# Softmax of the fused cross-attention kernel moved from TensorE transposes in PSUM to 32×32 VectorE transposes in SBUF, with a new attention layout, visit order and slot plan

A Trainium2 kernel in Tile, reviewed for correctness before it was run.

## The reference

~~~python
import numpy as np
import jax
import jax.numpy as jnp
def _softmax(x, axis=-1):
    return jax.nn.softmax(x, axis=axis)
def _gelu(x):
    return jax.nn.gelu(x, approximate=True)
def _silu(x):
    return jax.nn.silu(x)
def _sigmoid(x):
    return jax.nn.sigmoid(x)
def _layernorm(x, axis=-1, eps=1e-05):
    m = jnp.mean(x, axis=axis, keepdims=True)
    v = jnp.var(x, axis=axis, keepdims=True)
    return (x - m) / jnp.sqrt(v + eps)
def _scatter_add(tgt, idx, src, axis=0):
    return tgt.at[idx].add(src)
def _segment_sum(src, seg, n):
    return jax.ops.segment_sum(src, seg, n)
kernel_name = 'mk_xattn_seq_d1_seqx_r2_2a8985'
def setup_inputs(seed: int=0):
    np.random.seed(seed)
    _w = jnp.asarray
    def _rec_inputs():
        import jax
        import jax.numpy as jnp
        _rk = jax.random.key(seed)
        x = -0.000125 + 0.9999 * jax.random.normal(jax.random.fold_in(_rk, 1), (8, 1024, 1024), jnp.float32)
        _lenS = 1024 - jax.random.randint(jax.random.fold_in(_rk, 7), (8,), 0, max(1, 1024 // 4) + 1, jnp.int32)
        _lenS2 = 64 - jax.random.randint(jax.random.fold_in(_rk, 8), (8,), 0, max(1, 64 // 4) + 1, jnp.int32)
        _ctx_1024P = jax.random.normal(jax.random.fold_in(_rk, 11), (8, 16, 512), jnp.float32)
        _ctx_1024c = jax.random.dirichlet(jax.random.fold_in(_rk, 511), 0.3 * jnp.ones((16,), jnp.float32), (8, 64))
        _ctx_1024t = jnp.einsum('bsk,bkd->bsd', _ctx_1024c, _ctx_1024P)
        _ctx_1024t = _ctx_1024t * jax.lax.rsqrt(jnp.mean(jnp.square(_ctx_1024t)) + 1e-12) * 0.953939
        ctx_1024 = 4.13588e-05 + 0.999923 * (_ctx_1024t + 0.3 * jax.random.normal(jax.random.fold_in(_rk, 611), (8, 64, 512), jnp.float32))
        return (x, ctx_1024)
    x, ctx_1024 = _rec_inputs()
    def _L0_xattn_setup():
        import jax, jax.numpy as jnp
        import numpy as np
        EPS = 1e-06
        def _rmsnorm(x, w):
            var = jnp.mean(jnp.square(x), axis=-1, keepdims=True)
            return x * jax.lax.rsqrt(var + EPS) * w
        key = jax.random.key(seed)
        ks = jax.random.split(key, 6)
        B, N, M = (4, 2048, 1024)
        d_model, memory_dim = (1024, 512)
        hidden_states = jax.random.normal(ks[0], (B, N, d_model), dtype=jnp.float32)
        memory = jax.random.normal(ks[1], (B, M, memory_dim), dtype=jnp.float32)
        W_mem = jax.random.normal(ks[2], (d_model, memory_dim), dtype=jnp.float32) / np.sqrt(memory_dim)
        W_gate = jax.random.normal(ks[3], (d_model, 2 * d_model), dtype=jnp.float32) / np.sqrt(2 * d_model)
        b_gate = jax.random.normal(ks[4], (d_model,), dtype=jnp.float32) * 0.01
        norm_w = jnp.ones((d_model,), dtype=jnp.float32)
        return {'hidden_states': hidden_states, 'memory': memory, 'W_mem': W_mem, 'W_gate': W_gate, 'b_gate': b_gate, 'norm_w': norm_w}
    _L0_xattn_all = _L0_xattn_setup()
    _L0_xattn_in = {k: v for k, v in _L0_xattn_all.items() if k in ('W_mem', 'W_gate', 'b_gate', 'norm_w')}
    del _L0_xattn_all
    return {'x': x, 'ctx_1024': ctx_1024, 'L0_xattn_W_mem': _L0_xattn_in['W_mem'], 'L0_xattn_W_gate': _L0_xattn_in['W_gate'], 'L0_xattn_b_gate': _L0_xattn_in['b_gate'], 'L0_xattn_norm_w': _L0_xattn_in['norm_w']}
def reference(x, ctx_1024, L0_xattn_W_mem, L0_xattn_W_gate, L0_xattn_b_gate, L0_xattn_norm_w):
    import jax
    import jax.numpy as jnp
    def _L0_xattn_ref(hidden_states, memory, W_mem, W_gate, b_gate, norm_w):
        import jax, jax.numpy as jnp
        import numpy as np
        EPS = 1e-06
        def _rmsnorm(x, w):
            var = jnp.mean(jnp.square(x), axis=-1, keepdims=True)
            return x * jax.lax.rsqrt(var + EPS) * w
        D = hidden_states.shape[-1]
        memory_proj = jnp.einsum('bme,de->bmd', memory, W_mem)
        scores = jnp.einsum('bnd,bmd->bnm', hidden_states, memory_proj) / jnp.sqrt(jnp.float32(D))
        attn = jax.nn.softmax(scores, axis=-1)
        memory_context = jnp.einsum('bnm,bmd->bnd', attn, memory_proj)
        gate_input = jnp.concatenate([hidden_states, memory_context], axis=-1)
        gate = jax.nn.sigmoid(jnp.einsum('bnf,df->bnd', gate_input, W_gate) + b_gate)
        fused = hidden_states + gate * memory_context
        return _rmsnorm(fused, norm_w)
    x = _L0_xattn_ref(x, ctx_1024, L0_xattn_W_mem, L0_xattn_W_gate, L0_xattn_b_gate, L0_xattn_norm_w)
    return x
~~~

## The kernel before

This version passed the check below.

~~~python
from contextlib import ExitStack
import concourse.bass as bass
import concourse.tile as tile
from concourse import mybir
from concourse.masks import make_identity
from concourse._compat import with_exitstack
F32 = mybir.dt.float32
AF = mybir.ActivationFunctionType
ALU = mybir.AluOpType
AX = mybir.AxisListType
PSUM = bass.MemoryType.PSUM
DRAM = bass.MemoryType.DRAM
P = 128
EPS = 1e-06
@with_exitstack
def tile_gated_cross_attention_rmsnorm(
    ctx: ExitStack,
    tc: tile.TileContext,
    x: bass.AP,
    mem: bass.AP,
    w_mem_t: bass.AP,
    w_gate_t: bass.AP,
    b_gate: bass.AP,
    norm_w: bass.AP,
    out: bass.AP,
):
    nc = tc.nc
    B, N, D = x.shape
    M, E = mem.shape[1:]
    QT = 4 * P
    QPB = N // QT
    NQ = B * QPB
    BM = B * M
    KD = D // P
    KE = E // P
    H = 512
    C = 256
    NPAIR = BM // P
    SCALE = 1.0 / float(D) ** 0.5
    Q4 = D // 4
    const = ctx.enter_context(tc.tile_pool(name="const", bufs=1))
    gpool = ctx.enter_context(tc.tile_pool(name="gpool", bufs=7))
    xqpool = ctx.enter_context(tc.tile_pool(name="xqpool", bufs=1))
    apool = ctx.enter_context(tc.tile_pool(name="apool", bufs=1))
    rot = ctx.enter_context(tc.tile_pool(name="rot", bufs=2))
    small = ctx.enter_context(tc.tile_pool(name="small", bufs=1))
    ps = ctx.enter_context(tc.tile_pool(name="ps", bufs=1, space=PSUM))
    ps_ctx = ctx.enter_context(tc.tile_pool(name="ps_ctx", bufs=2, space=PSUM))
    dram = ctx.enter_context(tc.tile_pool(name="dram", bufs=1, space=DRAM))
    pin = tc.keep_in_program_order
    def mm(o, lhsT, rhs, start, stop):
        pin(nc.tensor.matmul(o, lhsT, rhs, start=start, stop=stop, skip_group_check=True))
    def tt(eng, o, a, b, op):
        pin(eng.tensor_tensor(o, a, b, op))
    def load(o, i):
        pin(nc.sync.dma_start(o, i))
    def t4k(pool, shape, tag, name):
        return pool.tile(shape, F32, tag=tag, name=name)
    def rows_by_chunk(w, n):
        return w.rearrange("(p j) f -> p j f", j=n)
    def chunks(t, n):
        return t.rearrange("p s e -> p (s e)").rearrange("p (m j) -> p j m", j=n)
    def bank(tag, shape, name):
        return ps.tile(shape, F32, tag=tag, name=name)
    zeros = t4k(small, [P, C], "junk", "zeros")
    pin(nc.vector.memset(zeros, 0.0))
    pz = bank("af0", [P, C], "pz")
    for _ in range(4):
        mm(pz, zeros[:, :P], zeros, True, True)
    memr = mem.rearrange("b m e -> (b m) e").rearrange("(g p s) e -> g p s e", g=2, p=P)
    memq = [t4k(rot, [P, 2, E], "l2", f"memq{i}") for i in range(2)]
    wm = t4k(xqpool, [P, KE, D], "xq", "wm")
    wmr = w_mem_t.rearrange("(k p) d -> p k d", p=P)
    load(memq[0], memr[0])
    for k in (0, 1):
        load(wm[:, k, :], wmr[:, k, :])
    load(memq[1], memr[1])
    for k in (2, 3):
        load(wm[:, k, :], wmr[:, k, :])
    w2r = rows_by_chunk(w_gate_t[D:, :], KD)
    w2 = []
    for k in range(KD):
        t = t4k(*((gpool, [P, D], "gate") if k < 7 else (apool, [P, D], "s4")), f"w2_{k}")
        load(t, w2r[:, k, :])
        w2.append(t)
    w1 = [const.tile([P, 4, D], F32, name=f"w1_{h}") for h in range(2)]
    for h in range(2):
        load(w1[h], rows_by_chunk(w_gate_t[:D, :], KD)[:, 4 * h : 4 * h + 4, :])
    nw_sb = const.tile([P, D], F32, name="nw_sb")
    load(nw_sb, norm_w.partition_broadcast(P))
    xq = {}
    def load_xq(q):
        b, n0 = q // QPB, (q % QPB) * QT
        xq[q] = t4k(xqpool, [P, 16, Q4], "xq", f"xq{q}")
        src = x[b, n0 : n0 + QT, :].rearrange("(s c) (i e) -> i c s e", c=32, i=4)
        for i in range(4):
            load(xq[q][32 * i : 32 * (i + 1), :, :], src[i])
    R11, R21, R12, R22, T4, T1, T2 = range(7)
    outer_b = {
        o: w1[h][:, :, c * H : (c + 1) * H]
        for o, h, c in ((1, 0, 0), (7, 0, 1), (2, 1, 0), (3, 1, 1))
    }
    t_w2 = [const.tile([P, 4, H], F32, tag=f"t{o}", name=f"t{i}_w2") for i, o in ((1, 6), (2, 4))]
    inner_t = {}
    def w1_place(o):
        if o in (5, 6, 4):
            outer_b[o] = const.tile([P, 4, H], F32, tag=f"t{o}", name=f"t{o}")
        inner_t[o] = const.tile([P, 3, 2, C], F32, tag=f"it{o}", name=f"it{o}")
    def w_op(o, s):
        if s >= T4:
            return inner_t[o][:, s - T4, :, :]
        k, n = {R11: (0, 0), R21: (1, 0), R12: (0, 1), R22: (1, 1)}[s]
        return outer_b[o][:, 2 * k : 2 * k + 2, n * C : (n + 1) * C]
    ident = const.tile([P, P], F32, name="ident")
    make_identity(nc, ident)
    eps_sb = const.tile([P, 1], F32, name="eps_sb")
    nc.gpsimd.memset(eps_sb, EPS)
    mpd = dram.tile([P, KD, BM], F32, name="mpd")
    mgd = dram.tile([2, BM, D], F32, name="mgd")
    memT = [t4k(rot, [P, 2, BM], "u", f"memT{i}") for i in range(2)]
    def transpose_mem(g):
        cols = slice(g * (BM // 2), (g + 1) * (BM // 2))
        for k in range(KE):
            for r in range(2):
                n = 2 * g + r
                pin(
                    nc.tensor.transpose(
                        pt[k][:, n * P : (n + 1) * P], memq[g][:, r, k * P : (k + 1) * P], ident
                    )
                )
            o = memT[k // 2][:, k % 2, cols]
            copy = nc.scalar.copy if (k < 2 if g else k % 2) else nc.vector.tensor_copy
            pin(
                copy(
                    o.rearrange("p (c r) -> p r c", r=2),
                    pt[k][:, cols].rearrange("p (r c) -> p r c", r=2),
                )
            )
    pt = [bank("b", [P, BM], "pt0")]
    pt += [ps_ctx.tile([P, BM], F32, tag="ctx", name=f"pt{k}") for k in (1, 2)]
    pt += [bank("c", [P, BM], "pt3")]
    def outer_sum(o, a, b, k=slice(0, 4)):
        tt(nc.vector, outer_b[o][:, k], outer_b[a][:, k], outer_b[b][:, k], ALU.subtract)
    def inner_sum(eng, o, n):
        s, a, b = ((T1, R12, R11), (T2, R22, T1), (R12, R22, R12), (T4, R21, T2))[n]
        tt(eng, w_op(o, s), w_op(o, a), w_op(o, b), ALU.subtract)
    def inner_sums(eng, o):
        w1_place(o)
        for n in range(4):
            inner_sum(eng, o, n)
    KH = KD // 2
    HM = BM // 2
    mpT = [[t4k(apool, [P, KH, HM], f"a{r + 1}{h + 1}", f"mpT{r}{h}") for h in range(2)] for r in range(2)]
    (m11, m12), (m21, m22) = mpT
    setup_banks = ["af0", "ed0", "af1", "ed1", "b", "ctx", "ctx", "c"]
    setup_next = 0
    def setup_bank(name):
        nonlocal setup_next
        tag = setup_banks[setup_next % 8]
        setup_next += 1
        return (ps_ctx if tag == "ctx" else ps).tile([P, H], F32, tag=tag, name=name)
    def split(t, r):
        return t.rearrange("p k (m j) -> p k j m", j=KD)[:, :, KH * r : KH * (r + 1), :]
    def pm_left(pool, tag, name):
        return t4k(pool, [P, 2, KH, P], tag, name)
    def pm_product(n, l, r, k_first=False):
        pgs = [setup_bank(f"pm{n}_{i}") for i in range(2)]
        if not isinstance(l, tuple):
            l = l[:, 0], l[:, 1]
        order = [(j, k) for j in range(KH) for k in range(2)]
        if k_first:
            order.sort(key=lambda jk: jk[1])
        for j, k in order:
            o = pgs[j // 2][:, (j % 2) * HM : (j % 2 + 1) * HM]
            mm(o, l[k][:, j, :], r[:, k, :], j % 2 == 0 and k == 0, k == 1)
        return pgs
    def pm_sum(o, a, pgs):
        for i in range(2):
            js = slice(2 * i, 2 * i + 2)
            pg = pgs[i].rearrange("p (j n) -> p j n", n=HM)
            tt(nc.vector, o[:, js], a[:, js], pg, ALU.add)
    w11, w12 = (split(wm[:, 2 * k : 2 * k + 2, :], 0) for k in range(2))
    w21, w22 = (split(wm[:, 2 * k : 2 * k + 2, :], 1) for k in range(2))
    e11, e12 = (memT[0][:, :, c * HM : (c + 1) * HM] for c in range(2))
    e21, e22 = (memT[1][:, :, c * HM : (c + 1) * HM] for c in range(2))
    pu = const.tile([P, KH, H], F32, tag="t5", name="pm_t5")[:, :, :HM]
    ps4 = const.tile([P, 3, 2, C], F32, tag="it5", name="pm_it5")[:, :2]
    ps4 = ps4.rearrange("p a k c -> p (a k c)").rearrange("p (k j m) -> p k j m", k=2, j=KH)
    ps1 = pm_left(apool, "s1", "pm_s1")
    ps2 = pm_left(apool, "s2", "pm_s2")
    ps3 = pm_left(small, "mg", "pm_s3")
    in_it7 = const.tile([P, 3, 2, C], F32, tag="it7", name="pm_it7")
    pt1, pt2 = in_it7[:, 0], in_it7[:, 1]
    def pm_dense(o):
        t = const.tile([P, 3, 2, C], F32, tag=f"it{o}", name=f"pm_it{o}")[:, :2]
        return t.rearrange("p a k c -> p (a k c)").rearrange("p (k j m) -> p k j m", k=2, j=KH)
    pw22, pw, pw_b = pm_dense(1), pm_dense(2), pm_dense(3)
    transpose_mem(0)
    pin(nc.gpsimd.tensor_copy(pw[:, 0], w11[:, 1]))
    pin(nc.scalar.copy(pw[:, 1], w12[:, 0]))
    p1 = pm_product(1, (w11[:, 0], pw[:, 0]), e11, True)
    for k in range(2):
        tt(nc.vector, ps1[:, k], w21[:, k], w22[:, k], ALU.add)
    transpose_mem(1)
    pin(nc.scalar.copy(pw_b[:, 0], w12[:, 1]))
    for i in range(2):
        pin(
            nc.scalar.copy(
                pu[:, 2 * i : 2 * i + 2], p1[i].rearrange("p (j n) -> p j n", n=HM)
            )
        )
    for k in range(2):
        pin(nc.scalar.copy(pw22[:, k], w22[:, k]))
    pgs = pm_product(2, (pw[:, 1], pw_b[:, 0]), e21, True)
    tt(nc.vector, pt1, e12, e11, ALU.subtract)
    tt(nc.vector, ps2, ps1, w11, ALU.subtract)
    tt(nc.vector, pt2, e22, pt1, ALU.subtract)
    pm_sum(m11, pu, pgs)
    p5 = pm_product(5, ps1, pt1)
    tt(nc.vector, ps3, w11, w21, ALU.subtract)
    tt(nc.vector, ps4, w12, ps2, ALU.subtract)
    tt(nc.gpsimd, e12, e22, e12, ALU.subtract)
    tt(nc.gpsimd, e21, e21, pt2, ALU.subtract)
    p6 = pm_product(6, ps2, pt2)
    pm_sum(pu, pu, p6)
    pm_sum(m21, pu, p5)
    pgs = pm_product(7, ps3, e12)
    pm_sum(m22, m21, pgs)
    pm_sum(m12, pu, pgs)
    w1_place(5)
    outer_sum(5, 7, 1)
    b11, b12, b21, b22 = (
        [w2[h * KH + k][:, c * H : (c + 1) * H] for k in range(KH)]
        for h in range(2)
        for c in range(2)
    )
    t1, t2 = ([t[:, k, :] for k in range(KH)] for t in t_w2)
    def w2_sum(eng, o, a, b):
        for k in range(KH):
            tt(eng, o[k], a[k], b[k], ALU.subtract)
    w2_sum(nc.gpsimd, t1, b12, b11)
    w2_sum(nc.gpsimd, t2, b22, t1)
    w2_sum(nc.gpsimd, b12, b22, b12)
    inner_sums(nc.gpsimd, 1)
    pgs = pm_product(3, ps4, e22)
    pm_sum(m21, m21, pgs)
    p4 = pm_product(4, pw22, e21)
    A, S, L2, O = {}, {}, {}, {}
    sTs, attns, attnTs, scs, dens, mps, mgs = {}, {}, {}, {}, {}, {}, {}
    def where(q, t=0):
        return q // QPB, (q % QPB) * QT + t * P
    def transpose_x(q, t, half):
        key = q, t // 2, half
        if key not in A:
            A[key] = t4k(
                apool, [P, KH, 2 * P], f"a{t // 2 + 1}{half + 1}", f"a{t // 2 + 1}{half + 1}_{q}"
            )
        r = t % 2
        pin(
            nc.vector.transpose(
                A[key][:, :, r * P : (r + 1) * P],
                chunks(xq[q][:, 4 * t : 4 * t + 4, :], KD)[:, half * KH : (half + 1) * KH],
            )
        )
    def outer_s(q, n):
        a11, a12, a21, a22 = (A.get((q, r, h)) for r in range(2) for h in range(2))
        if n == 3:
            S[q, 3] = a21
            tt(nc.vector, a21, a11, a21, ALU.subtract)
            return
        s = S[q, n] = t4k(apool, [P, KH, 2 * P], f"s{n}", f"s{n}_{q}")
        if n == 1:
            tt(nc.vector, s, a21, a22, ALU.add)
        elif n == 2:
            tt(nc.vector, s, S[q, 1], a11, ALU.subtract)
        else:
            tt(nc.vector, s, a12, S[q, 2], ALU.subtract)
    def left(q, o):
        return {
            1: lambda: A[q, 0, 0],
            2: lambda: A[q, 0, 1],
            3: lambda: S[q, 4],
            4: lambda: A[q, 1, 1],
            5: lambda: S[q, 1],
            6: lambda: S[q, 2],
            7: lambda: S[q, 3],
        }[o]()
    def quarters(l):
        return l[:, 0:2, 0:P], l[:, 2:4, 0:P], l[:, 0:2, P:], l[:, 2:4, P:]
    def inner_s(q, o, part):
        l11, l12, l21, l22 = quarters(left(q, o))
        if part == 0:
            L2[q, o] = t4k(rot, [P, 4, 2, P], "l2", f"l2_{q}_{o}")
        s1, s2, s3, s4 = (L2[q, o][:, i, :, :] for i in range(4))
        if part == 0:
            tt(nc.gpsimd, s1, l21, l22, ALU.add)
            tt(nc.gpsimd, s2, s1, l11, ALU.subtract)
        else:
            tt(nc.gpsimd, s3, l11, l21, ALU.subtract)
            tt(nc.gpsimd, s4, l12, s2, ALU.subtract)
    def scores(q):
        tags = (f"af{sets}", f"ed{sets}") if q else ("b", "c")
        pst = [bank(t, [P, 2 * P], f"psT{q}_{t}") for t in tags]
        mpb = mps[q // QPB]
        for k in range(KD):
            for g in range(2):
                rows = slice(g * P // 2, (g + 1) * P // 2)
                for r in range(2):
                    mm(
                        pst[g][r * M : (r + 1) * M, :],
                        mpb[rows, k, :],
                        A[q, r, k // KH][rows, k % KH, :],
                        k == 0,
                        k == KD - 1,
                    )
        sT = t4k(small, [P, 2, P], "e", f"sT{q}")
        pin(nc.scalar.copy(sT.rearrange("p t c -> p (t c)"), pst[0]))
        sTs[q] = sT, pst[1]
    def add_scores(q):
        sT, part = sTs[q]
        flat = sT.rearrange("p t c -> p (t c)")
        tt(nc.vector, flat, flat, part, ALU.add)
        sTs[q] = sT
    def transpose_scores(q):
        sc = ps_ctx.tile([P, 4, M], F32, tag="ctx", name=f"sc{q}")
        sT = sTs.pop(q)
        for t in range(2):
            pin(
                nc.tensor.transpose(
                    sc[:, 2 * t : 2 * t + 2, :].rearrange("p r m -> p (r m)"), sT[:, t, :], ident
                )
            )
        scs[q] = sc
    def softmax_a(q):
        sc = scs.pop(q)
        mx = t4k(small, [P, 4], "mx", f"mx{q}")
        pin(nc.vector.tensor_reduce(mx, sc, AX.X, ALU.max))
        pin(nc.scalar.activation(mx, mx, AF.Copy, scale=-SCALE))
        e = attns[q] = t4k(small, [P, 4, M], "e", f"e{q}")
        den = dens[q] = t4k(small, [P, 4], "den", f"den{q}")
        for t in range(4):
            pin(
                nc.scalar.activation(
                    e[:, t], sc[:, t], AF.Exp, bias=mx[:, t : t + 1], scale=SCALE, accum_out=den[:, t : t + 1]
                )
            )
    def softmax_b(q):
        e, den = attns[q], dens.pop(q)
        pin(nc.vector.reciprocal(den, den))
        for t in range(4):
            pin(nc.scalar.activation(e[:, t], e[:, t], AF.Copy, scale=den[:, t : t + 1]))
    def transpose_attn(q):
        attn = attns.pop(q)
        pa = ps_ctx.tile([P, 2, P], F32, tag="ctx", name=f"pa{q}")
        for t in range(2):
            pin(
                nc.tensor.transpose(
                    pa[:, t, :],
                    attn[:, 2 * t : 2 * t + 2, :].rearrange("p r m -> p (r m)"),
                    ident,
                )
            )
        at = attnTs[q] = t4k(small, [P, 8, P], "attnT", f"attnT{q}")
        for g in (1, 0):
            for r in range(2):
                pin(
                    nc.scalar.copy(
                        at[g * M : (g + 1) * M, 2 * r : 2 * r + 2, :], pa[r * M : (r + 1) * M]
                    )
                )
    def attn_difference(q):
        at = attnTs[q]
        tt(nc.vector, at[M:P, 4:6, :], at[M:P, 0:2, :], at[M:P, 2:4, :], ALU.subtract)
        tt(nc.vector, at[M:P, 6:8, :], at[M:P, 2:6:2, :], at[M:P, 3:6:2, :], ALU.subtract)
    def load_mp(b):
        mps[b] = t4k(small, [P, KD, M], "mpb", f"mpb{b}")
        load(mps[b], mpd[:, :, b * M : (b + 1) * M])
    def load_mg(b):
        mgs[b] = t4k(small, [P, D], "mg", f"mg{b}")
        for g in range(2):
            load(mgs[b][g * M : (g + 1) * M, :], mgd[g, b * M : (b + 1) * M, :])
    def add_bias(rows):
        pin(
            nc.gpsimd.dma_start(
                rows, b_gate.partition_broadcast(rows.shape[0]), accum_op=ALU.add
            )
        )
    def store_mpT(r, h):
        load(mpd[:, h * KH : (h + 1) * KH, r * HM : (r + 1) * HM], mpT[r][h])
    for r, h in ((0, 0), (1, 1), (1, 0)):
        store_mpT(r, h)
    def mp_step(eng, tag, pool, a, b, op):
        t = t4k(pool, [P, KH, HM], tag, f"mp_{tag}")
        tt(eng, t, a, b, op)
        return t
    def store_mp(g):
        r, n = g // 2, g % 2
        mpq = const.tile([P, 4, Q4], F32, tag=f"it{(4, 6, 2, 3)[g]}", name=f"mpq{g}")
        for h in range(2):
            pin(
                nc.vector.transpose(
                    chunks(mpq, KD)[:, h * KH : (h + 1) * KH],
                    mpT[r][h][:, :, n * P : (n + 1) * P],
                )
            )
        for i in range(4):
            load(
                mgd[0, g * P : (g + 1) * P, i * Q4 : (i + 1) * Q4].rearrange(
                    "(s c) e -> c s e", c=32
                ),
                mpq[32 * i : 32 * (i + 1), :, :],
            )
    def mg_product(n, l, r):
        pgs = []
        for t in range(2):
            pg = setup_bank(f"pg{n}_{t}")
            for k in range(KH):
                mm(pg, l[:, k, t * P : (t + 1) * P], r[k], k == 0, k == KH - 1)
            pgs.append(pg)
        return pgs
    def mg_tile(pool, tag, name):
        return t4k(pool, [P, 2, H], tag, name)
    def mg_sum(o, a, pgs):
        for t in range(2):
            tt(nc.vector, o[:, t, :], a[:, t, :], pgs[t], ALU.add)
    def store_mg(o, r, h):
        load(
            mgd[1, r * HM : (r + 1) * HM, h * H : (h + 1) * H].rearrange("(t p) e -> p t e", p=P),
            o,
        )
    s1 = mp_step(nc.vector, "s1", apool, m21, m22, ALU.add)
    s2 = mp_step(nc.vector, "s2", apool, s1, m11, ALU.subtract)
    pm_sum(m12, m12, p4)
    store_mpT(0, 1)
    load_xq(0)
    outer_sum(7, 3, 7)
    w1_place(7)
    s3 = mp_step(nc.gpsimd, "junk", small, m11, m21, ALU.subtract)
    for n in range(4):
        inner_sum(nc.gpsimd, 7, n)
    c11 = mg_tile(rot, "u", "mg_c11")
    c12 = mg_tile(rot, "u", "mg_c12")
    c21 = mg_tile(rot, "l2", "mg_c21")
    c22 = mg_tile(small, "mg", "mg_c22")
    pgs = mg_product(1, m11, b11)
    for t in range(2):
        pin(nc.scalar.copy(c11[:, t, :], pgs[t]))
    for g in (2, 3, 0, 1):
        store_mp(g)
    load_mp(0)
    pgs = mg_product(6, s2, t2)
    mg_sum(c21, c11, pgs)
    tt(nc.gpsimd, s2, m12, s2, ALU.subtract)
    for t in range(4):
        transpose_x(0, t, 0)
    for part in range(2):
        inner_s(0, 1, part)
    pgs = mg_product(5, s1, t1)
    mg_sum(c12, c21, pgs)
    w1_place(6)
    outer_sum(6, 3, 5)
    for n in range(4):
        inner_sum(nc.gpsimd, 5, n)
    pgs = mg_product(2, m12, b21)
    mg_sum(c11, c11, pgs)
    store_mg(c11, 0, 0)
    w2_sum(nc.vector, b21, b21, t2)
    w1_place(4)
    outer_sum(4, 2, 6)
    for o in (6, 4):
        for n in range(4):
            inner_sum(nc.gpsimd, o, n)
    for t in range(2):
        transpose_x(0, t, 1)
    pgs = mg_product(7, s3, b12)
    mg_sum(c22, c12, pgs)
    mg_sum(c21, c21, pgs)
    store_mg(c22, 1, 1)
    pgs = mg_product(4, m22, b21)
    mg_sum(c21, c21, pgs)
    store_mg(c21, 1, 0)
    for t in (2, 3):
        transpose_x(0, t, 1)
    outer_s(0, 1)
    pgs = mg_product(3, s2, b22)
    mg_sum(c12, c12, pgs)
    store_mg(c12, 0, 1)
    outer_s(0, 2)
    load_mg(0)
    due, beside = {}, {}
    def at(slot, fn, *args):
        due.setdefault(slot, []).append(lambda: fn(*args))
    def mid(key, fn, *args):
        beside.setdefault(key, []).append(lambda: fn(*args))
    ORDER = (1, 6, 7, 5, 4, 2, 3)
    SLOTS = 49
    def plan(q):
        t0 = SLOTS * q
        nxt = q + 1 < NQ
        for i, o in enumerate(ORDER):
            for part, t in ((0, 1), (1, 2)):
                if i + 1 < len(ORDER):
                    at(t0 + 7 * i + t, inner_s, q, ORDER[i + 1], part)
                elif nxt:
                    at(t0 + 7 * i + t, inner_s, q + 1, ORDER[0], part)
        if q == 0:
            at(t0 + 7, scores, q)
            at(t0 + 8, add_scores, q)
        at(t0 + (3 if q else 7), outer_s, q, 3)
        at(t0 + (11 if q else 22), outer_s, q, 4)
        at(t0 + 9, transpose_scores, q)
        at(t0 + 10, softmax_a, q)
        at(t0 + 13, softmax_b, q)
        at(t0 + 18, transpose_attn, q)
        at(t0 + 22, attn_difference, q)
        if not nxt:
            at(t0 + 12, load_last)
            return
        at(t0 + 2, load_xq, q + 1)
        for i, t, half in (
            (20, 0, 0), (21, 1, 0), (23, 2, 0), (25, 3, 0), (37, 2, 1), (38, 3, 1), (42, 0, 1)
        ):
            at(t0 + i, transpose_x, q + 1, t, half)
        mid((q, 3, 1), transpose_x, q + 1, 1, 1)
        mid((q, 3), scores, q + 1)
        at(t0 + 46, add_scores, q + 1)
        mid((q, 3), outer_s, q + 1, 1)
        mid((q, 3), outer_s, q + 1, 2)
        if (q + 1) % QPB == 0:
            at(t0 + 10, load_mp, (q + 1) // QPB)
            at(t0 + 49, load_mg, (q + 1) // QPB)
        if q == 0:
            at(t0 + 8, add_bias, mgs[0][M:P, :])
            at(t0 + 20, add_bias, mgd[1, M:, :])
    for o in (2, 3):
        w1_place(o)
    for i, (o, n) in enumerate((o, n) for o in (2, 3) for n in range(4)):
        if i in (4, 5):
            mid((0, 4), inner_sum, nc.vector, o, n)
        else:
            at((3, 4, 5, 6, None, None, 33, 35)[i], inner_sum, nc.vector, o, n)
    slot = 0
    def step():
        nonlocal slot
        for fn in due.pop(slot, ()):
            fn()
    def gated(q, t, h, pc):
        g = O[q, t][:, h * H : (h + 1) * H]
        tt(nc.vector, g, g, pc, ALU.mult)
    def sigmoid(q, t, h):
        g = O[q, t][:, h * H : (h + 1) * H]
        pin(nc.scalar.activation(g, g, AF.Sigmoid))
    def residual(q, t):
        b, n0 = where(q, t)
        pin(nc.gpsimd.dma_start(O[q, t], x[b, n0 : n0 + P, :], accum_op=ALU.add))
    rst = {}
    def square(q, t):
        if t % 2 == 0:
            rst[q, t // 2] = t4k(rot, [P, 2], "ss", f"ss{q}_{t // 2}")
        ss = rst[q, t // 2]
        junk = t4k(small, [P, D], "junk", f"junk{q}_{t}")
        pin(
            nc.scalar.activation(
                junk, O[q, t], AF.Square, accum_out=ss[:, t % 2 : t % 2 + 1]
            )
        )
        if t % 2 == 1:
            pin(nc.scalar.activation(ss, ss, AF.Sqrt, bias=eps_sb, scale=1.0 / D))
    def norm(q, t, h):
        b, n0 = where(q, t)
        rstd = rst[q, t // 2]
        if t % 2 == 0 and h == 0:
            pin(nc.vector.reciprocal(rstd, rstd))
        g = O[q, t]
        cols = slice(h * H, (h + 1) * H)
        pin(
            nc.vector.scalar_tensor_tensor(
                g[:, cols],
                g[:, cols],
                rstd[:, t % 2 : t % 2 + 1],
                nw_sb[:, cols],
                ALU.mult,
                ALU.mult,
            )
        )
        if h == 1:
            load(out[b, n0 : n0 + P, :], g)
            del O[q, t]
    xl, halves = {}, {}
    def load_last():
        b, n0 = where(NQ - 1)
        tl = t4k(xqpool, [P, 4, D], "xq", "xl")
        load(tl, x[b, n0 : n0 + QT, :].rearrange("(t p) d -> p t d", p=P))
        for t in range(4):
            xl[t] = tl[:, t, :]
    def last_gated(t, h, pc):
        q = NQ - 1
        gated(q, t, h, pc)
        cols = slice(h * H, (h + 1) * H)
        g = O[q, t][:, cols]
        tt(nc.vector, g, g, xl[t][:, cols], ALU.add)
        first = t not in halves
        if first:
            halves[t] = t4k(small, [P, 3], f"halves{t}", f"halves{t}"), h
        if t > 1 and not first:
            at(slot + (2 if t == 3 else 1), last_square, t, h)
        else:
            last_square(t, h)
    def last_square(t, h):
        g = O[NQ - 1, t][:, h * H : (h + 1) * H]
        ss, first = halves[t]
        junk = t4k(small, [P, H], "junk", f"junk_{t}_{h}")
        pin(nc.scalar.activation(junk, g, AF.Square, accum_out=ss[:, h : h + 1]))
        if h == first:
            pin(
                nc.scalar.activation(
                    ss[:, 2:3], ss[:, h : h + 1], AF.Identity, bias=eps_sb, scale=1.0 / D
                )
            )
    def last_root(t):
        ss, first = halves[t]
        h = 1 - first
        pin(
            nc.scalar.activation(
                ss[:, 2:3], ss[:, h : h + 1], AF.Sqrt, bias=ss[:, 2:3], scale=1.0 / D
            )
        )
    def last_weigh(t, h):
        cols = slice(h * H, (h + 1) * H)
        g = O[NQ - 1, t][:, cols]
        tt(nc.gpsimd, g, g, nw_sb[:, cols], ALU.mult)
    def last_norm(t, h):
        b, n0 = where(NQ - 1, t)
        rstd = halves[t][0][:, 2:3]
        if h == 0:
            pin(nc.vector.reciprocal(rstd, rstd))
        cols = slice(h * H, (h + 1) * H)
        g = O[NQ - 1, t][:, cols]
        if t == 2:
            pin(nc.scalar.activation(g, g, AF.Copy, scale=rstd))
        else:
            pin(
                nc.vector.scalar_tensor_tensor(g, g, rstd, nw_sb[:, cols], ALU.mult, ALU.mult)
            )
        load(out[b, n0 : n0 + P, cols], g)
    def sqrt_table():
        t = t4k(small, [P, 1], "warm", "warm")
        pin(nc.scalar.activation(t, eps_sb, AF.Sqrt))
    def blocks(q, row, r, h):
        t = 2 * row + r
        if (q, t) not in O:
            O[q, t] = t4k(gpool, [P, D], "gate", f"gate{q}_{t}")
        return O[q, t].rearrange("p (n c) -> p n c", c=C)[:, 2 * h : 2 * h + 2]
    SUMS = {
        1: [((0, 0), None)],
        6: [((0, 1), (0, 0))],
        7: [((1, 0), (0, 1))],
        5: [((1, 1), (1, 0)), ((0, 1), (0, 1))],
        4: [((1, 0), (1, 0))],
        2: [((0, 0), (0, 0))],
        3: [((0, 1), (0, 1))],
    }
    EXT = {5: (1, 1, 2), 4: (1, 0, 2), 2: (0, 0, 0), 3: (0, 1, 4)}
    SECOND = {4: 5, 3: 2}
    NEG = {4: 6, 3: 7}
    TOKENS = slice(0, P // 2), slice(P // 2, P)
    sets = 0
    held = {}
    def visit(q, o, pcs, af, ed):
        row, h, g = EXT[o]
        at_, mg = attnTs[q], mgs[q // QPB]
        second = o in SECOND
        for r, k in ((0, af), (1, ed)):
            cols = slice(h * H, (h + 1) * H)
            for t in TOKENS:
                mm(pcs[r][t, :], at_[0:M, 2 * row + r, t], mg[0:M, cols], True, True)
            if second and r == 0:
                for n, left in ((0, g + r), (1, NEG[o])):
                    part = mg[M:P, h * H + n * C : h * H + (n + 1) * C]
                    for t in TOKENS:
                        mm(k[t, n], at_[M:P, left, t], part, False, True)
            else:
                whole = k.rearrange("p n c -> p (n c)")
                for t in TOKENS:
                    mm(whole[t, :], at_[M:P, g + r, t], mg[M:P, cols], second, True)
    def pre(q, o, u3, u4):
        for dst, src in SUMS[o]:
            if src is None:
                continue
            if u3 is not None:
                d, a = blocks(q, dst[0], 1, dst[1]), blocks(q, src[0], 1, src[1])
                tt(nc.gpsimd, d, a, u3.unsqueeze(1).to_broadcast([P, 2, C]), ALU.add)
            if u4 is not None:
                d, a = blocks(q, dst[0], 0, dst[1]), blocks(q, src[0], 0, src[1])
                tt(nc.gpsimd, d[:, 1], a[:, 1], u4, ALU.add)
    def fin_ed(q, o, ed, u3, n=None):
        for dst, src in SUMS[o][n] if n is not None else SUMS[o]:
            d = blocks(q, dst[0], 1, dst[1])
            tt(nc.vector, d, u3.unsqueeze(1).to_broadcast([P, 2, C]) if src is None else d, ed, ALU.add)
    def fin_af(q, o, af, u4, n=None):
        for dst, src in SUMS[o][n] if n is not None else SUMS[o]:
            d = blocks(q, dst[0], 0, dst[1])
            if src is None:
                pin(nc.vector.tensor_copy(d[:, 0], af[:, 0]))
                tt(nc.vector, d[:, 1], u4, af[:, 1], ALU.add)
            elif src == dst:
                tt(nc.vector, d, d, af, ALU.add)
            elif src[0] == dst[0]:
                a = O[q, 2 * dst[0]].rearrange("p (n c) -> p n c", c=C)[:, 0:4:3]
                tt(nc.vector, d, a, af, ALU.add)
            else:
                tt(nc.vector, d[:, 0], blocks(q, src[0], 0, src[1])[:, 0], af[:, 0], ALU.add)
                tt(nc.vector, d[:, 1], d[:, 1], af[:, 1], ALU.add)
    def gate(q, t, h, pc, w):
        sigmoid(q, t, h)
        if q + 1 == NQ:
            at(slot + w, last_gated, t, h, pc)
        else:
            at(slot + w, gated, q, t, h, pc)
    def outer_product(q, o):
        nonlocal slot, sets
        l11, l12, l21, l22 = quarters(left(q, o))
        s1, s2, s3, s4 = (L2[q, o][:, i, :, :] for i in range(4))
        nxt = q + 1 < NQ
        af = bank(f"af{sets}", [P, 2, C], f"af{q}_{o}")
        ed = bank(f"ed{sets}", [P, 2, C], f"ed{q}_{o}")
        sets ^= 1
        second = o in SECOND
        def product(out, lhsT, s, start):
            nonlocal slot
            for k in range(2):
                mm(out, lhsT[:, k, :], w_op(o, s)[:, k, :], start and k == 0, k == 1)
            slot += 1
        ut = t4k(rot, [P, 4, C], "u", f"u{q}_{o}")
        p1, u2, u3, u4 = (ut[:, i, :] for i in range(4))
        step()
        product(af[:, 0], l11, R11, True)
        pin(nc.scalar.copy(p1, af[:, 0]))
        step()
        kb = bank("b", [P, C], f"kB{q}_{o}")
        product(kb, s2, T2, True)
        tt(nc.vector, u2, p1, kb, ALU.add)
        step()
        kc = bank("c", [P, C], f"kC{q}_{o}")
        product(kc, s3, R12, True)
        tt(nc.vector, u3, u2, kc, ALU.add)
        pre(q, o, u3, None)
        if second:
            f = SECOND[o]
            faf, fed, fu3, fu4 = held.pop((q, f))
            frow, fh, _ = EXT[f]
            fp = [bank(t, [P, H], f"pc{q}_{f}_{r}") for r, t in enumerate("bc")]
            visit(q, f, fp, faf, fed)
            pcs = [ps_ctx.tile([P, H], F32, tag="ctx", name=f"pc{q}_{o}_{r}") for r in range(2)]
            visit(q, o, pcs, af, ed)
        for fn in beside.pop((q, o, 0), ()):
            fn()
        if second:
            one = slice(0, 1)
            fin_af(q, f, faf, fu4, one)
            gate(q, 2 * frow, fh, fp[0], 0)
            fin_ed(q, f, fed, fu3, one)
            gate(q, 2 * frow + 1, fh, fp[1], 1)
            rest = slice(1, 2)
            fin_af(q, f, faf, fu4, rest)
            fin_ed(q, f, fed, fu3, rest)
        for fn in beside.pop((q, o, 1), ()):
            fn()
        for fn in beside.pop((q, o), ()):
            fn()
        step()
        product(ed[:, 0], l22, T4, not second)
        step()
        product(ed[:, 1], s1, T1, False)
        tt(nc.vector, u4, u2, ed[:, 1], ALU.add)
        pre(q, o, None, u4)
        first = o in SECOND.values()
        if first:
            held[q, o] = af, ed, u3, u4
        else:
            fin_ed(q, o, ed, u3)
        if second:
            row, h, _ = EXT[o]
            gate(q, 2 * row + 1, h, pcs[1], 2 if o == 3 and not nxt else 1)
        step()
        product(af[:, 1], s4, R22, False)
        step()
        product(af[:, 0], l12, R21, False)
        if not first:
            fin_af(q, o, af, u4)
        if second:
            if o == 4 and not nxt:
                at(slot + 1, gate, q, 2 * row, h, pcs[0], 1)
            else:
                gate(q, 2 * row, h, pcs[0], 1)
        if second and not nxt:
            c, d = 2 * row, 2 * row + 1
            if o == 3:
                sqrt_table()
            when = (3, 4, 4, None, 10, 11) if o == 4 else (0, 2, 2, 2, 3, 3)
            if o == 4:
                for h_ in range(2):
                    mid((q, 3, 0), last_weigh, c, h_)
            at(slot + when[0], last_root, d)
            at(slot + when[1], last_root, c)
            for w_, (t, h_) in zip(when[2:], ((d, 0), (d, 1), (c, 0), (c, 1))):
                if w_ is None:
                    mid((q, 3, 0), last_norm, t, h_)
                else:
                    at(slot + w_, last_norm, t, h_)
        elif second:
            c, d = 2 * row, 2 * row + 1
            for t in (d, c):
                at(slot + 5, residual, q, t)
            if row == 0:
                when = (22, 23, -1, None, 33, -2) if q + 2 < NQ else (17, 18, 20, 22, 24, -1)
            else:
                when = (17, 18, 22, 24, 29, 31)
            at(slot + when[0], square, q, c)
            at(slot + when[1], square, q, d)
            for w_, (t, h_) in zip(when[2:], ((c, 0), (c, 1), (d, 0), (d, 1))):
                if w_ is None:
                    mid((q + 1, 4), norm, q, t, h_)
                elif w_ < 0:
                    mid((q + 1, 4, 0) if w_ == -1 else (q + 1, 3), norm, q, t, h_)
                else:
                    at(slot + w_, norm, q, t, h_)
        del L2[q, o]
    for q in range(NQ):
        plan(q)
        for o in ORDER:
            outer_product(q, o)
    while due:
        slot = min(due)
        step()
def kernel(x, ctx_1024, L0_xattn_W_mem, L0_xattn_W_gate, L0_xattn_b_gate, L0_xattn_norm_w):
    import numpy as np
    import concourse.bacc as bacc
    from concourse.bass_utils import run_bass_kernel_spmd
    nc = bacc.Bacc("TRN2", target_bir_lowering=False, num_devices=1)
    arrays = {
        "in_x": np.ascontiguousarray(x),
        "in_mem": np.ascontiguousarray(ctx_1024),
        "in_w_mem_t": np.ascontiguousarray(np.asarray(L0_xattn_W_mem).T),
        "in_w_gate_t": np.ascontiguousarray(np.asarray(L0_xattn_W_gate).T),
        "in_b_gate": np.ascontiguousarray(L0_xattn_b_gate),
        "in_norm_w": np.ascontiguousarray(L0_xattn_norm_w),
    }
    args = [
        nc.dram_tensor(n, a.shape, mybir.dt.from_np(a.dtype), kind="ExternalInput").ap()
        for n, a in arrays.items()
    ]
    args.append(nc.dram_tensor("out_0", tuple(np.shape(x)), F32, kind="ExternalOutput").ap())
    with tile.TileContext(nc) as tc:
        tile_gated_cross_attention_rmsnorm(tc, *args)
    r = run_bass_kernel_spmd(nc, [arrays], core_ids=[0])
    return r.results[0]["out_0"]
~~~

## The change

The score tile is turned by VectorE in 32×32 blocks inside SBUF, so the softmax no longer needs TensorE transposes or the two "ctx" PSUM tiles. Each token's 64 scores then lie on two neighbouring partition quadrants. Row maxima and sums are therefore taken per quadrant and joined with a copy from the partner quadrant. A second block transpose turns the weights back, and the upper partition half keeps the token tiles in swapped order, which `upper` accounts for. Gate and context products are issued bank by bank in a new order, and some work moves from VectorE to ScalarE and GpSimd.

~~~diff
--- before.py
+++ after.py
@@ -37,8 +37,9 @@
     C = 256
     NPAIR = BM // P
     SCALE = 1.0 / float(D) ** 0.5
     Q4 = D // 4
+    B32 = 32
     const = ctx.enter_context(tc.tile_pool(name="const", bufs=1))
     gpool = ctx.enter_context(tc.tile_pool(name="gpool", bufs=7))
     xqpool = ctx.enter_context(tc.tile_pool(name="xqpool", bufs=1))
     apool = ctx.enter_context(tc.tile_pool(name="apool", bufs=1))
@@ -245,9 +246,9 @@
     pgs = pm_product(3, ps4, e22)
     pm_sum(m21, m21, pgs)
     p4 = pm_product(4, pw22, e21)
     A, S, L2, O = {}, {}, {}, {}
-    sTs, attns, attnTs, scs, dens, mps, mgs = {}, {}, {}, {}, {}, {}, {}
+    sTs, attnTs, scs, mxs, dens, mps, mgs = {}, {}, {}, {}, {}, {}, {}
     def where(q, t=0):
         return q // QPB, (q % QPB) * QT + t * P
     def transpose_x(q, t, half):
         key = q, t // 2, half
@@ -320,59 +321,63 @@
         sT, part = sTs[q]
         flat = sT.rearrange("p t c -> p (t c)")
         tt(nc.vector, flat, flat, part, ALU.add)
         sTs[q] = sT
-    def transpose_scores(q):
-        sc = ps_ctx.tile([P, 4, M], F32, tag="ctx", name=f"sc{q}")
+    def turn_scores(q):
         sT = sTs.pop(q)
-        for t in range(2):
-            pin(
-                nc.tensor.transpose(
-                    sc[:, 2 * t : 2 * t + 2, :].rearrange("p r m -> p (r m)"), sT[:, t, :], ident
-                )
-            )
-        scs[q] = sc
-    def softmax_a(q):
-        sc = scs.pop(q)
-        mx = t4k(small, [P, 4], "mx", f"mx{q}")
-        pin(nc.vector.tensor_reduce(mx, sc, AX.X, ALU.max))
-        pin(nc.scalar.activation(mx, mx, AF.Copy, scale=-SCALE))
-        e = attns[q] = t4k(small, [P, 4, M], "e", f"e{q}")
-        den = dens[q] = t4k(small, [P, 4], "den", f"den{q}")
-        for t in range(4):
+        sc = scs[q] = t4k(small, [P, 2 * P // B32, B32], "sc", f"sc{q}")
+        pin(nc.vector.transpose(sc.rearrange("p n m -> p (n m)"), sT.rearrange("p t c -> p (t c)")))
+        mx = mxs[q] = t4k(small, [P, 2, 8], "mx", f"mx{q}")
+        pin(nc.vector.tensor_reduce(mx[:, 0], sc, AX.X, ALU.max))
+    def other_half(o, i):
+        for g in range(4):
+            pin(nc.scalar.copy(o[g * B32 : (g + 1) * B32], i[(g ^ 1) * B32 : ((g ^ 1) + 1) * B32]))
+    def softmax_max(q):
+        mx = mxs[q]
+        other_half(mx[:, 1], mx[:, 0])
+    def softmax_exp(q):
+        sc, mx = scs[q], mxs.pop(q)
+        den = dens[q] = t4k(small, [P, 2, 8], "den", f"den{q}")
+        tt(nc.vector, mx[:, 0], mx[:, 0], mx[:, 1], ALU.max)
+        pin(nc.scalar.activation(mx[:, 0], mx[:, 0], AF.Copy, scale=-SCALE))
+        for n in range(8):
             pin(
                 nc.scalar.activation(
-                    e[:, t], sc[:, t], AF.Exp, bias=mx[:, t : t + 1], scale=SCALE, accum_out=den[:, t : t + 1]
+                    sc[:, n],
+                    sc[:, n],
+                    AF.Exp,
+                    bias=mx[:, 0, n : n + 1],
+                    scale=SCALE,
+                    accum_out=den[:, 0, n : n + 1],
                 )
             )
-    def softmax_b(q):
-        e, den = attns[q], dens.pop(q)
-        pin(nc.vector.reciprocal(den, den))
-        for t in range(4):
-            pin(nc.scalar.activation(e[:, t], e[:, t], AF.Copy, scale=den[:, t : t + 1]))
-    def transpose_attn(q):
-        attn = attns.pop(q)
-        pa = ps_ctx.tile([P, 2, P], F32, tag="ctx", name=f"pa{q}")
-        for t in range(2):
+        other_half(den[:, 1], den[:, 0])
+    def softmax_scale(q):
+        sc, den = scs[q], dens.pop(q)
+        tt(nc.vector, den[:, 0], den[:, 0], den[:, 1], ALU.add)
+        pin(nc.vector.reciprocal(den[:, 0], den[:, 0]))
+        for n in range(8):
+            pin(nc.scalar.activation(sc[:, n], sc[:, n], AF.Copy, scale=den[:, 0, n : n + 1]))
+    def turn_attn(q):
+        sc = scs.pop(q)
+        at = attnTs[q] = t4k(small, [P, 8, P], "attnT", f"attnT{q}")
+        pin(
+            nc.vector.transpose(
+                at[:, 0:2].rearrange("p t c -> p (t c)"), sc.rearrange("p n m -> p (n m)")
+            )
+        )
+        for g in (1, 0):
             pin(
-                nc.tensor.transpose(
-                    pa[:, t, :],
-                    attn[:, 2 * t : 2 * t + 2, :].rearrange("p r m -> p (r m)"),
-                    ident,
+                nc.scalar.copy(
+                    at[g * M : (g + 1) * M, 2:4, :], at[(1 - g) * M : (2 - g) * M, 0:2, :]
                 )
             )
-        at = attnTs[q] = t4k(small, [P, 8, P], "attnT", f"attnT{q}")
-        for g in (1, 0):
-            for r in range(2):
-                pin(
-                    nc.scalar.copy(
-                        at[g * M : (g + 1) * M, 2 * r : 2 * r + 2, :], pa[r * M : (r + 1) * M]
-                    )
-                )
+    def upper(left):
+        return left ^ 2 if left < 4 else left
     def attn_difference(q):
         at = attnTs[q]
-        tt(nc.vector, at[M:P, 4:6, :], at[M:P, 0:2, :], at[M:P, 2:4, :], ALU.subtract)
-        tt(nc.vector, at[M:P, 6:8, :], at[M:P, 2:6:2, :], at[M:P, 3:6:2, :], ALU.subtract)
+        tt(nc.gpsimd, at[M:P, 4:6, :], at[M:P, 2:4, :], at[M:P, 0:2, :], ALU.subtract)
+        tt(nc.gpsimd, at[M:P, 6:8, :], at[M:P, 0:5:4, :], at[M:P, 1:6:4, :], ALU.subtract)
     def load_mp(b):
         mps[b] = t4k(small, [P, KD, M], "mpb", f"mpb{b}")
         load(mps[b], mpd[:, :, b * M : (b + 1) * M])
     def load_mg(b):
@@ -507,21 +512,21 @@
             at(t0 + 7, scores, q)
             at(t0 + 8, add_scores, q)
         at(t0 + (3 if q else 7), outer_s, q, 3)
         at(t0 + (11 if q else 22), outer_s, q, 4)
-        at(t0 + 9, transpose_scores, q)
-        at(t0 + 10, softmax_a, q)
-        at(t0 + 13, softmax_b, q)
-        at(t0 + 18, transpose_attn, q)
-        at(t0 + 22, attn_difference, q)
+        when = (9, 10, 11, 16, 19, 23) if q == 0 else (1, 8, 9, 15, 19, 23)
+        steps = turn_scores, softmax_max, softmax_exp, softmax_scale, turn_attn, attn_difference
+        for t, fn in zip(when, steps):
+            at(t0 + t, fn, q)
         if not nxt:
             at(t0 + 12, load_last)
             return
         at(t0 + 2, load_xq, q + 1)
         for i, t, half in (
-            (20, 0, 0), (21, 1, 0), (23, 2, 0), (25, 3, 0), (37, 2, 1), (38, 3, 1), (42, 0, 1)
+            (20, 0, 0), (21, 1, 0), (23, 2, 0), (25, 3, 0), (37, 2, 1), (38, 3, 1)
         ):
             at(t0 + i, transpose_x, q + 1, t, half)
+        mid((q, 3, 0), transpose_x, q + 1, 0, 1)
         mid((q, 3, 1), transpose_x, q + 1, 1, 1)
         mid((q, 3), scores, q + 1)
         at(t0 + 46, add_scores, q + 1)
         mid((q, 3), outer_s, q + 1, 1)
@@ -665,25 +670,24 @@
     NEG = {4: 6, 3: 7}
     TOKENS = slice(0, P // 2), slice(P // 2, P)
     sets = 0
     held = {}
-    def visit(q, o, pcs, af, ed):
+    def visit(q, o, r, pc, k):
         row, h, g = EXT[o]
         at_, mg = attnTs[q], mgs[q // QPB]
         second = o in SECOND
-        for r, k in ((0, af), (1, ed)):
-            cols = slice(h * H, (h + 1) * H)
+        cols = slice(h * H, (h + 1) * H)
+        for t in TOKENS:
+            mm(pc[t, :], at_[0:M, 2 * row + r, t], mg[0:M, cols], True, True)
+        if second and r == 0:
+            for n, left in ((0, g + r), (1, NEG[o])):
+                part = mg[M:P, h * H + n * C : h * H + (n + 1) * C]
+                for t in TOKENS:
+                    mm(k[t, n], at_[M:P, upper(left), t], part, False, True)
+        else:
+            whole = k.rearrange("p n c -> p (n c)")
             for t in TOKENS:
-                mm(pcs[r][t, :], at_[0:M, 2 * row + r, t], mg[0:M, cols], True, True)
-            if second and r == 0:
-                for n, left in ((0, g + r), (1, NEG[o])):
-                    part = mg[M:P, h * H + n * C : h * H + (n + 1) * C]
-                    for t in TOKENS:
-                        mm(k[t, n], at_[M:P, left, t], part, False, True)
-            else:
-                whole = k.rearrange("p n c -> p (n c)")
-                for t in TOKENS:
-                    mm(whole[t, :], at_[M:P, g + r, t], mg[M:P, cols], second, True)
+                mm(whole[t, :], at_[M:P, upper(g + r), t], mg[M:P, cols], second, True)
     def pre(q, o, u3, u4):
         for dst, src in SUMS[o]:
             if src is None:
                 continue
@@ -700,9 +704,9 @@
     def fin_af(q, o, af, u4, n=None):
         for dst, src in SUMS[o][n] if n is not None else SUMS[o]:
             d = blocks(q, dst[0], 0, dst[1])
             if src is None:
-                pin(nc.vector.tensor_copy(d[:, 0], af[:, 0]))
+                pin(nc.scalar.copy(d[:, 0], af[:, 0]))
                 tt(nc.vector, d[:, 1], u4, af[:, 1], ALU.add)
             elif src == dst:
                 tt(nc.vector, d, d, af, ALU.add)
             elif src[0] == dst[0]:
@@ -749,11 +753,13 @@
             f = SECOND[o]
             faf, fed, fu3, fu4 = held.pop((q, f))
             frow, fh, _ = EXT[f]
             fp = [bank(t, [P, H], f"pc{q}_{f}_{r}") for r, t in enumerate("bc")]
-            visit(q, f, fp, faf, fed)
             pcs = [ps_ctx.tile([P, H], F32, tag="ctx", name=f"pc{q}_{o}_{r}") for r in range(2)]
-            visit(q, o, pcs, af, ed)
+            visit(q, o, 0, pcs[0], af)
+            visit(q, f, 0, fp[0], faf)
+            visit(q, f, 1, fp[1], fed)
+            visit(q, o, 1, pcs[1], ed)
         for fn in beside.pop((q, o, 0), ()):
             fn()
         if second:
             one = slice(0, 1)
~~~

## The check

The check is the build for the chip, then a run in the instruction-level simulator with its race detector on. The run must end, and the outputs must be finite and agree with the reference within bounds. The ways it can end:

A. it passes
B. a data race: two accesses to the same memory (SBUF, PSUM or DRAM) that nothing orders, a PSUM bank conflict among them
C. a semaphore race: a wait that different increments can meet, or an increment or clear that is not ordered with a wait and can change what the wait sees
D. deadlock or hang: instructions wait on each other for ever, whether the build finds the cycle, the simulator stops, or the run times out
E. NaN or inf turns up in an output or on the way
F. wrong values: finite, but they differ from the reference by more than the check allows
G. a read of memory that was never written or still holds another tile's data, or an access out of bounds
H. the build refuses the kernel: no space, an operand or instruction that the hardware rules do not allow, or a check of the builder such as low-precision accumulation
I. the chip stops the program with an error

## The review, before the run

**Block transpose and softmax.** `sT` holds partition 64r+m and column 128t+c. Write m = 32h+l, with l the offset within a quadrant, and column = 32n+cl. Then `turn_scores` gives sc[32(2r+h)+cl, n, l]. The two halves of a token lie in quadrants 2r and 2r+1, which is the pair that `g ^ 1` swaps. All four quadrants of `mx[:, 1]` and `den[:, 1]` are written before they are read. Both halves get the same joined maximum and the same joined sum. The VectorE skill page says the transpose works in independent 32×32 blocks, and `transpose_x` already relies on this in fp32.

**Attention layout.** `turn_attn` puts at[64r+m, t, c] in slots 0:2. The copy with g=0 fills lower 2:4 with r=1, so the lower index equals the tile number. The copy with g=1 fills upper 2:4 with r=0, so the upper index is the tile number ^ 2. `upper` maps 0,1,2,3 to 2,3,0,1 and leaves 4..7 alone.
- Upper 4:6 is at[2:4] − at[0:2], which is tiles 0,1 minus tiles 2,3, as before.
- `0:5:4` selects 0,4 and `1:6:4` selects 1,5. Slot 6 is tile 2 − tile 3, and slot 7 is at4 − at5, as before.
- Lower 4:8 is never written and never read, because `pc` uses only `2 * row + r`.

**PSUM groups in `visit`.** Each bank keeps its own order.
- `af` has had `product(af[:, 0], l11, R11, True)`, which clears the whole bank's bits. The visit then accumulates on columns 0:256 and overwrites 256:512.
- For the second of a pair, `ed` starts with `second` True in two 64-partition halves. These are different quadrants, so neither clears the other. `product(ed[:, 0], l22, T4, not second)` then adds.
- `faf` and `fed` only accumulate.
- - Among the visit's own matmuls, row tiles 0 and 64 never share a bank: `pc` takes the lower rows and `k` the upper.

**Slots and deadlock.**
- `sc`: written at t0+1 (9 for q=0), last read at t0+19.
- `mx`: ends in `softmax_exp`, `den` in `softmax_scale`.
- `attnT`: written at t0+19. Its previous tile's last read is the visit of o=3 in the previous trip.
- `e`: now holds only `sT`, released before the next `scores`.
- `ctx`: only `pcs` remains in the main loop. `gated` for the previous pair is issued well before the next pair's first write.
- `transpose_x(q+1, 0, 1)` moves later, to `(q, 3, 0)`. The old a12 tile ends at slot 41. `scores(q+1)` runs in the later `(q, 3)` group, so its input is complete.
- `attn_difference` at slot 23 precedes the first visit, which follows slot 30.
- `gate` pool: O[q,1] is first written in `fin_ed`, then O[q,0] by the ScalarE copy. Six of seven buffers are live. O[q,2] needs O[q-1,2], whose norm ends at slot 10.

**Space.** Per partition, with small tiles rounded up to 32 bytes: const 104,992, gate 28,672, xq 16,384, apool 28,672, rot 16,448 and small about 16,672. The sum is about 211,840 bytes. The SBUF skill page gives about 208 KiB usable (212,992), so roughly 1.1 KiB is left. This is tight but fits.

**Operands.** The quadrant copies start at 0/32/64/96 with 32 partitions, and the half copies at 0/64 with 64. GpSimd touches only SBUF. The VectorE joins read two inputs that start in the same quadrant. No reference to the removed `attns` remains.

**Least trusted place.** `pin(nc.scalar.copy(d[:, 0], af[:, 0]))` is followed by a VectorE read of `af[:, 1]`. These are two engines reading one PSUM bank, with disjoint output columns and no data dependency. The PSUM skill page counts read against read as a collision. What orders them is Tile's bank-level tracking, which serialises any same-bank pair of two engines within a tensor, so this holds.

**Numerics.** The arithmetic is still fp32 with maximum subtraction. Only the summation order of the denominator changes.

Chances: A 86, B 4, C 1, D 2, E 0.5, F 2, G 1, H 3, I 0.5.

Forecast: A

## The result

The version passed the check. It also gave the right result on a Trainium2 chip.

## Why

The run settles only the outcome: this version passed, and it was right on a chip. No run with a part left out is shown, so the reasons below come from the code, and the slips named are not run.

**Joining the two halves of a token.** `turn_scores` puts score m = 32h + l of token row-pair r in quadrant 2r + h. The copy from `(g ^ 1) * B32` swaps exactly those two quadrants. With `g ^ 2` it would join maxima and sums of different token tiles, and the weights would be finite but wrong.

The copies go into a second plane, `mx[:, 1]` or `den[:, 1]`, before one instruction combines the planes. For the sum this matters. If quadrant pairs were added in place one after the other, the second quadrant would add an already joined sum.

**A tag of its own for `sc`.** `pin(nc.vector.transpose(sc.rearrange(...), sT.rearrange(...)))` is both the first write of `sc` and the last read of `sT`, which holds the one slot of tag `"e"`. In the old code `e` could share that tag, because `sT` had already gone through TensorE into a "ctx" tile. Had `sc` taken tag `"e"`, its first write would have waited for a slot that the same instruction must release.

**The swapped upper half.** After `turn_attn`, lower slot s holds tile s, and upper slot s holds tile s ^ 2 for s below 4. Three places agree on this:
- `upper(left)` remaps 0 to 3 and leaves the differences in 4 to 7 alone.
- The first difference now takes `at[M:P, 2:4, :]` minus `at[M:P, 0:2, :]`, still tiles 0,1 minus tiles 2,3.
- The second takes slots 0,4 minus 1,5, still tile 2 minus tile 3 and slot 4 minus slot 5.

The old operand order would have flipped the sign of slots 4 and 5. The old strides would have put tile 0 minus tile 1 in slot 6.

**Accumulation in the visited banks.** The new order goes through eight banks, four of products and four of context, but keeps each bank's own sequence. `af` starts with `product(af[:, 0], l11, R11, True)`, and the visit then runs with start False. For a second product, `visit(q, o, 1, pcs[1], ed)` starts the bank, and `product(ed[:, 0], l22, T4, not second)` adds to it. Had that visit moved past the T4 product, its start flag would have made it overwrite T4's result.

**The moved transpose.** `mid((q, 3, 0), transpose_x, q + 1, 0, 1)` comes after slots 35 to 41, where product 2 last reads the old a12 tile. It comes before the `(q, 3)` group, where `scores(q+1)` reads the new one. Behind `scores`, half of that tile's columns would have been read unwritten.

**Two engines on one bank.** `nc.scalar.copy(d[:, 0], af[:, 0])` and the VectorE add from `af[:, 1]` share a bank. They read one PSUM tile, and Tile orders same-bank accesses within a tensor. The pass agrees with this but does not isolate it.

**Space.** The build shows that the pools fit. No total is shown, so the review's figure of 211,840 bytes per partition is a count, not a reading.

## On a chip

Here the chip run was made and was right, so the pass carried over for that run. Whether another timing on the chip, above all ScalarE and VectorE close together on the `af` bank, would do the same rests on the order that Tile inserts, and no further run is shown.

## The review in hindsight

The forecast was right. The deciding step was the index work in "Attention layout": "the lower index equals the tile number" and "the upper index is the tile number ^ 2". Carrying those two maps through `upper`, both differences and the `pc` reads closed the likeliest way to finite but wrong values. The per-bank reading of the visit order and the ranking of the ScalarE copy as least trusted were also sound.

Two steps were thin. On the `gate` pool the review goes from "Six of seven buffers are live" straight to O[q,2]. It leaves out that O[q,3] needs a buffer before O[q,2] does, in `pre` of product 7. The conclusion stands, since O[q-1,2] is done by slot 10. On slots it lists `sc` without saying why it needs a tag apart from `sT`, which is where a one-word slip would have blocked the build.

## What to carry to other kernels

When a layout changes, write the map from slot to logical tile for each partition half, and carry it through every reader, signs of differences and strided slices included. When two tiles share a one-slot tag, look for an instruction that first writes one while it last reads the other. When accumulating matmuls are reordered across banks, check the order and the start flag within each bank.
